# A change to a kernel

A Trainium2 kernel in raw Bass. Each change is traced through the code before it is run; then its result is given, and at the end why.

## The inputs

From the reference program:

~~~python
kernel_name = 'mk_perceiver_d2_seqx_r8_890e76'
~~~

The reference program's inputs, by name, type and shape:

~~~text
x: float32 [32, 64, 256]
ctx_512: float32 [32, 1601, 64]
L0_xattn_Wq: float32 [2048, 256]
L0_xattn_w_kc_q: float32 [16, 128, 192]
L0_xattn_w_kc_kv: float32 [16, 128, 64]
L0_xattn_W_qr: float32 [16, 192, 64]
L0_xattn_W_kr: float32 [16, 64, 64]
L0_xattn_Wo: float32 [256, 2048]
L0_attn_w_qkv: float32 [768, 256]
L0_attn_b_qkv: float32 [768]
L0_attn_w_out: float32 [256, 256]
L0_attn_b_out: float32 [256]
L0_ffn_Wr: float32 [16, 256]
L0_ffn_br: float32 [16]
L0_ffn_W1: float32 [1024, 256]
L0_ffn_W2: float32 [256, 1024]
L1_xattn_Wq: float32 [256, 256]
L1_xattn_Wkv_expand: float32 [512, 64]
L1_xattn_Wout: float32 [256, 256]
L1_attn_Wq: float32 [256, 2048]
L1_attn_bq: float32 [2048]
L1_attn_Wk: float32 [256, 128]
L1_attn_bk: float32 [128]
L1_attn_Wv: float32 [256, 128]
L1_attn_bv: float32 [128]
L1_attn_Wo: float32 [2048, 256]
L1_attn_bo: float32 [256]
L1_ffn_Wr: float32 [256, 8]
L1_ffn_We: float32 [8, 256, 256]
L1_ffn_be: float32 [8, 256]
~~~

## The kernel

This version passes the check below. Parts that the changes do not touch are left out, as marked.

~~~python
from contextlib import ExitStack
import concourse.bass as bass
from concourse import mybir
ALU = mybir.AluOpType
ACT = mybir.ActivationFunctionType
AX = mybir.AxisListType
F32 = mybir.dt.float32
F16 = mybir.dt.float16
I32 = mybir.dt.int32
P = 128
B, S, D = 32, 64, 256
L, DC = 1601, 64
H = 16
TOK = B * S
# ... lines 15 to 18 left out
QC = H * S
# ... lines 20 to 27 left out
GT = 4
NG = NT // GT
GTOK = GT * P
# ... lines 31 to 38 left out
class Steps:
    def __init__(self, engine, sem, base=0):
        self.engine, self.sem, self.base, self.n = engine, sem, base, 0
    def then(self, instruction, passed=None):
# ... lines 43 to 45 left out
        if passed:
            self.engine.sem_inc(passed, 1)
LN_STEPS = 14
def layernorm_rows(dve, steps, x_tiles, out_tiles, stats, mv, half_var, root, work, passed=None):
    n = len(x_tiles)
    for t in range(n - 1):
        dve.bn_stats(stats[:, t, :], x_tiles[t])
    steps.then(dve.bn_stats(stats[:, n - 1, :], x_tiles[n - 1]), passed)
# ... lines 54 to 57 left out
    dve.tensor_scalar(half_var[:, 0:n], v, EPS, -0.5, ALU.add, ALU.mult)
    steps.then(dve.tensor_scalar(work[:, 0:n], v, EPS, None, ALU.add))
    steps.then(dve.tensor_scalar(root[:, 0:n].bitcast(I32), work[:, 0:n].bitcast(I32), 1, None, ALU.logical_shift_right))
    steps.then(dve.tensor_scalar(root[:, 0:n].bitcast(I32), root[:, 0:n].bitcast(I32), -1.0, float(0x5F3759DF), ALU.mult, ALU.add))
    for _ in range(3):
        steps.then(dve.tensor_tensor(work[:, 0:n], root[:, 0:n], root[:, 0:n], ALU.mult))
        steps.then(dve.tensor_tensor(work[:, 0:n], work[:, 0:n], half_var[:, 0:n], ALU.mult))
        steps.then(dve.scalar_tensor_tensor(out=root[:, 0:n], in0=work[:, 0:n], scalar=1.5, in1=root[:, 0:n], op0=ALU.add, op1=ALU.mult))
    for t in range(n):
        last = dve.tensor_scalar(out_tiles[t], x_tiles[t], mv[:, t, 0:1], root[:, t:t + 1], ALU.subtract, ALU.mult)
    return last
def part_one(nc, a, x_res, ident, own, own_in):
    with ExitStack() as ctx:
        def sb(name, shape, dt=F32):
            return ctx.enter_context(nc.sbuf_tensor(name, shape, dt))
        def sem(name):
            return ctx.enter_context(nc.semaphore(name))
# ... lines 75 to 81 left out
        q_shift = [sb(f"q_shift{j}", [P, H, S], F16) for j in range(2)]
# ... lines 83 to 107 left out
        q_both = [sb(f"q_both{j}", [P, H, S], F16) for j in range(2)]
# ... lines 109 to 117 left out
        mixed = sb("mixed", [P, HH, 2, S])
# ... lines 119 to 145 left out
        spread_ready = sem("spread_ready")
# ... lines 147 to 169 left out
        def _(pool):
            def step(i, is_first, is_last):
                for j in range(2):
                    b = 2 * i + j
                    for k in range(1, KT):
# ... lines 175 to 182 left out
                        pool.tensor_tensor(sums[j][:, :, :], before[:, :, :], probs[k % RING][:, :, :], ALU.add).then_inc(sum_added, 1)
            walk(pool, lambda: None, step)
        @block.scalar
        def _(act):
            def query_copy(tile):
                for piece in range(2):
# ... lines 189 to 191 left out
                    act.activation(q_hi[:, 4 * piece:4 * piece + 4, :].rearrange("p a t -> p (a t)"), w_bank[piece][:, :], ACT.Copy).then_inc(query_high, 1)
            def key_copy(b, j, n):
                w = min(4 * P, KEYS - 512 * n)
                act.wait_ge(turned_ready, 4 * b + n + 1)
                act.activation(k_high[j][:, 512 * n:512 * n + w], w_bank[n % 2][:, 0:w], ACT.Copy).then_inc(key_high, 1)
            def double(b, j):
                act.wait_ge(rope_done, b + 1)
                act.activation(kv_pair[:, :, 1, :], kv_pair[:, :, 0, :], ACT.Copy).then_inc(doubled, 1)
            def fill_kv(b, j, first_use=False):
                if not first_use:
                    act.wait_ge(value_done, KT * (b - 1))
                act.activation(kv[j][:, :, :], kv_pair[:, :, 0, :], ACT.Copy).then_inc(kv_filled, 1)
            def shift_copy(b, j):
                for c in range(2):
                    act.wait_ge(shift_ready, 2 * b + c + 1)
                    act.activation(q_shift[j][DC:DC + 2, 8 * c:8 * c + 8, :].rearrange("p h s -> p (h s)"), w_bank[c][0:2, :], ACT.Copy).then_inc(shift_placed, 1)
# ... lines 208 to 215 left out
            def step(i, is_first, is_last):
                for j in range(2):
# ... lines 218 to 221 left out
                    for u in range(UNITS):
# ... lines 223 to 232 left out
                        act.activation(probs[k % RING][:, half, :], s_bank[u % 2][:, :], ACT.Exp).then_inc(exp_done, 1)
# ... lines 234 to 245 left out
                    act.activation(held[:, :], v_bank[:, :], ACT.Copy).then_inc(held_done, 1)
            walk(act, first, step)
        @block.vector
        def _(dve):
            def rope(b, j):
# ... lines 251 to 258 left out
                dve.tensor_tensor(kv_pair[:, :, 0, :], kv_pair[:, :, 0, :], turned[:, :, :], ALU.add).then_inc(rope_done, 1)
            def query_lows(tile):
                for piece in range(2):
# ... lines 262 to 264 left out
                    dve.tensor_tensor(lo, w_bank[piece][:, :], hi, ALU.subtract).then_inc(query_low, 1)
            def stack(b, j):
# ... lines 267 to 269 left out
                for e in range(2):
                    src = slice(DC * e, DC * e + DC)
                    dve.tensor_copy(q_both[j][0:DC, e::2, :], q_hi[src, :, S * j:S * j + S])
                    dve.tensor_copy(q_shift[j][0:DC, e::2, :], q_hi[src, :, S * j:S * j + S])
                    last = dve.tensor_copy(q_both[j][DC:P, e::2, :], q_lo[src, :, S * j:S * j + S])
                last.then_inc(stacked, 1)
            def key_lows(b, j):
                for n in range(4):
                    w = min(4 * P, KEYS - 512 * n)
                    dve.wait_ge(key_high, 4 * b + n + 1)
                    dve.tensor_tensor(k_low[j][0:DC, 512 * n:512 * n + w], w_bank[n % 2][0:DC, 0:w], k_high[j][0:DC, 512 * n:512 * n + w], ALU.subtract).then_inc(key_low, 1)
            def chunk(b, n):
                dve.wait_ge(chunk_ready, MAXES * b + n + 1)
                dve.tensor_reduce(maxes[:, n // NCH, n % NCH:n % NCH + 1], m_bank[n % MR][:, 0:CH], AX.X, ALU.max).then_inc(chunk_max, 1)
            def shift(b):
                dve.wait_ge(chunk_max, MAXES * (b + 1))
                dve.tensor_reduce(neg_max[:, :], maxes[:, :, :], AX.X, ALU.max, negate=True).then_inc(max_steps, 1)
# ... lines 287 to 289 left out
                dve.tensor_tensor(neg_max2[:, :, 1], neg_max[:, :], neg_max2[:, :, 0], ALU.subtract).then_inc(shift_known, 1)
# ... lines 291 to 293 left out
            def normalise(b, j, tile):
                dve.wait_ge(spread_ready, b + 1)
# ... lines 296 to 300 left out
            def add_out(tile):
                dve.wait_ge(out_ready, tile + 1)
                xt = x_res[:, bass.ds(tile, 1), :].rearrange("p a d -> p (a d)")
                dve.tensor_tensor(xt, w_bank[0][:, 0:D], xt, ALU.add).then_inc(x_added, 1)
# ... lines 305 to 344 left out
        def _(pe):
# ... lines 346 to 374 left out
            def score(b, j, u):
                t, half = divmod(u, 2)
                keys = slice(P * t, P * t + P)
                cols = slice(8 * half, 8 * half + 8)
                pe.matmul(s_bank[u % 2][:, :], k_high[j][:, keys], q_both[j][:, cols, :].rearrange("p h s -> p (h s)"), start=True, stop=False)
                pe.matmul(s_bank[u % 2][:, :], k_low[j][:, keys], q_shift[j][:, cols, :].rearrange("p h s -> p (h s)"), start=False, stop=True).then_inc(score_ready, 1)
            def values(b, j, t):
                for half in range(2):
                    last = pe.matmul(v_bank[DC * half:DC * half + DC, :], kv[j][:, t, :], probs[t % RING][:, half, :],
                                     start=(t == 0), stop=(t == KT - 1))
                last.then_inc(value_done, 1)
# ... lines 386 to 390 left out
            def spread_inverse(b):
# ... lines 392 to 394 left out
                last.then_inc(spread_ready, 1)
# ... lines 396 to 417 left out
            def step(i, is_first, is_last):
                for j in range(2):
# ... lines 420 to 424 left out
                    for u in range(UNITS):
# ... lines 426 to 448 left out
                        if u % 2 == 1 and t >= 1:
# ... lines 450 to 454 left out
                            values(b, j, t - 1)
# ... lines 456 to 477 left out
                    values(b, j, KT - 1)
# ... lines 479 to 483 left out
def fold(nc, a, x_res, ident, to_query, to_out, y_cols, load_ahead):
    HG = 8
    with ExitStack() as ctx:
        def sb(name, shape, dt=F32):
            return ctx.enter_context(nc.sbuf_tensor(name, shape, dt))
        def sem(name):
            return ctx.enter_context(nc.semaphore(name))
# ... lines 491 to 504 left out
        bank = [ctx.enter_context(nc.psum_tensor(f"fold_bank{k}", [P, 512], F32)) for k in range(8)]
# ... lines 506 to 524 left out
        def _(sp):
            def load_x(g):
                tiles = slice(GT * g, GT * g + GT)
                sp.dma_start(x_res[:, tiles, :], a["x"].rearrange("(t p) d -> p t d", p=P)[:, tiles, :]).then_inc(x_in[g], 16)
# ... lines 529 to 597 left out
        def _(act):
            def job(n):
                act.wait_ge(job_ready, n + 1)
                src = bank[n % FB][0:dests[n].shape[0], :]
                act.activation(dests[n], src.rearrange("p (h d) -> p h d", d=dests[n].shape[-1]), ACT.Copy).then_inc(job_copied, 1)
            def cols(g):
                for c in range(2):
                    act.wait_ge(cols_ready, 2 * g + c + 1)
                    act.activation(y_cols[:, c, GTOK * g:GTOK * g + GTOK], bank[FB + (2 * g + c) % 4][:, :], ACT.Copy).then_inc(cols_copied, 1)
            for n in range(6):
                job(n)
            cols(0)
            for n in range(6, 10):
                job(n)
            for g in range(1, NG):
                cols(g)
# ... lines 614 to 626 left out
PARTS = 5
NB0, TOP0 = 16, 4
NE, TOP1 = 8, 2
HF = 1024
HC = HF // P
HD = D // H
HPC = P // HD
PV = 2 * HD + 2
SM = GT * 2
# ... lines 636 to 641 stand in the diff
    steps.then(dve.tensor_tensor(diff, logits.unsqueeze(2).broadcast_to(shape), logits.unsqueeze(3).broadcast_to(shape), ALU.subtract))
    steps.then(dve.scalar_tensor_tensor(out=order.rearrange("p t i j -> p t (i j)"), in0=diff.rearrange("p t i j -> p t (i j)"), scalar=0.0,
                                        in1=tri.unsqueeze(1).broadcast_to([P, GT, n * n]), op0=ALU.is_equal, op1=ALU.mult))
    steps.then(dve.scalar_tensor_tensor(out=flat[1], in0=flat[0], scalar=0.0, in1=flat[1], op0=ALU.is_gt, op1=ALU.add))
    steps.then(dve.tensor_reduce(rank, order, AX.X, ALU.add))
    steps.then(dve.tensor_scalar(keep, rank, top - 0.5, None, ALU.is_lt))
def part_two(nc, a, out_dram, x_res, ident, own):
    with ExitStack() as ctx:
        def sb(name, shape, dt=F32):
            return ctx.enter_context(nc.sbuf_tensor(name, shape, dt))
        def sem(name):
            return ctx.enter_context(nc.semaphore(name))
# ... lines 654 to 658 left out
        w2 = sb("w2", [P, HC, D])
        x_wq = sb("x_wq", [P, 2, D])
        x_wk = sb("x_wk", [DC, D])
        x_wv = sb("x_wv", [DC, D])
        x_wo = sb("x_wo", [P, 2, D])
        router1 = sb("router1", [P, 2, NE])
        experts = sb("experts", [P, 2, NE, D])
        expert_b = sb("expert_b", [NE, D])
        block_mask = sb("block_mask", [P, P])
        causal = sb("causal", [P, S])
        head_mask = sb("head_mask", [P, HPC])
        pair_mask = sb("pair_mask", [P, D])
        tri0 = sb("tri0", [P, NB0 * NB0])
        tri1 = sb("tri1", [P, NE * NE])
        spread = sb("spread", [NB0, HC, P], F16)
        att_vo = [sb(f"att{s}_vo", [P, 2, D]) for s in range(2)]
        att_row = [sb(f"att{s}_row", [P, D]) for s in range(2)]
        bank = [ctx.enter_context(nc.psum_tensor(f"bank{k}", [P, 512], F32)) for k in range(8)]
        loads = {
            "att0_in": [(att_w[0][:, :, :, :], "att0_w"), (att_b[0][:, :], "att0_b"), (block_mask[:, :], "block_mask")],
            "ffn_in": [(router0[:, :, :], "router0"), (router0_b[:, :], "router0_b"), (tri0[:, :], "tri0"), (w1[:, :, :], "w1"), (spread[:, :, :], "spread"), (w2[:, :, :], "w2")],
            "cross_in": [(x_wq[:, :, :], "x_wq"), (x_wk[:, :], "x_wk"), (x_wv[:, :], "x_wv"), (head_mask[:, :], "head_mask"), (pair_mask[:, :], "pair_mask"),
# ... lines 681 to 691 left out
        fold_values(nc, bank, own, att_vo, att_row, load_weights)
        y = [sb(f"y2_{r}", [P, GT, D]) for r in range(2)]
        yt = sb("yt", [P, 2, GTOK])
# ... lines 695 to 700 left out
        vals = sb("vals", [P, GT, D])
# ... lines 702 to 711 left out
        keep = sb("keep", [P, GT, NB0])
        keep_t = sb("keep_t", [NB0, GTOK], F16)
        hidden = own["wo1"][:, :, :].rearrange("p (c a) d -> p c (a d)", c=HC)
        ctx_first = sb("ctx_first", [DC, 2 * GT, 2, S])
        xq = sb("xq", [P, 2, GTOK])
# ... lines 717 to 724 stand in the diff
        xo = vals
        xot = xq
        top = sb("top", [P, GT])
        gate = sb("gate", [P, GT, NE])
        gsum = sb("gsum", [P, GT])
        ginv = sb("ginv", [P, GT])
        gate_t = sb("gate_t", [NE, GTOK])
# ... lines 732 to 734 left out
        rows_ready = sem("rows2_ready")
        cols_ready = sem("cols2_ready")
        cols_copied = sem("cols2_copied")
        bias_added = sem("bias_added")
        lin_ready = sem("lin_ready")
# ... lines 740 to 745 stand in the diff
        att_turned = sem("att_turned")
        att_turned_copied = sem("att_turned_copied")
        att_mixed = sem("att_mixed")
        att_x = sem("att_x")
        x_new = sem("x_new")
# ... lines 751 to 754 left out
        gelu_done = sem("gelu_done")
        keep_turned = sem("keep_turned")
        keep_copied = sem("keep_copied")
        spread_ready = sem("spread_ready")
        hidden_masked = sem("hidden_masked")
        ffn_ready = sem("ffn_ready")
        first_in = sem("first_in")
        pair_v_const = sem("pair_v_const")
        xq_ready = sem("xq_ready")
        xk_ready = sem("xk_ready")
        xv_ready = sem("xv_ready")
        xq_copied = sem("xq_copied")
        xk1_copied = sem("xk1_copied")
# ... lines 768 to 772 left out
        xs_max = sem("xs_max")
        xs_shifted = sem("xs_shifted")
        xp_done = sem("xp_done")
        xpt_ready = sem("xpt_ready")
        xpt_copied = sem("xpt_copied")
# ... lines 778 to 784 left out
        logits1_ready = sem("logits1_ready")
        gate_steps = sem("gate_steps")
        gate_shifted = sem("gate_shifted")
        gate_exp = sem("gate_exp")
# ... lines 789 to 794 stand in the diff
        block = ctx.enter_context(nc.Block())
        SCALE = [float(D) ** -0.5, 1.0 / P]
        def x_tile(g, t):
            return x_res[:, bass.ds(g * GT + t, 1), :].rearrange("p a d -> p (a d)")
        def x_tiles(g, t, n):
            return x_res[:, bass.ds(g * GT + t, n), :].rearrange("p a d -> p (a d)")
        @block.sync
        def _(sp):
            def load(g):
                sp.dma_start(ctx_first[:, :, :, :], a["ctx_first"][:, bass.ds(g * 2 * GT, 2 * GT), :, :]).then_inc(first_in, 16)
            def step(i, ahead):
                for r in range(2):
                    if ahead or r == 0:
                        sp.wait_ge(xv_ready, 4 * (2 * i + r) + 4)
                        load(2 * i + r + 1)
                for r in range(2):
                    g = 2 * i + r
                    sp.wait_ge(x_new, 2 * PARTS * i + 2 * PARTS - 1 + r)
                    sp.dma_start(out_dram[bass.ds(g * GTOK, GTOK), :].rearrange("(t p) d -> p t d", p=P), x_res[:, bass.ds(g * GT, GT), :]).then_inc(stored, 16)
            sp.dma_start(pair_v[:, :, :, :], a["pair_v"]).then_inc(pair_v_const, 16)
# ... lines 815 to 820 left out
        def _(pool):
            with pool.Fori(0, NG // 2) as i:
                def add_row(s, r):
                    pool.wait_ge(rows_ready, 2 * PARTS * i + 6 * s + r + 1)
                    pool.sem_inc(pool_passed, 1)
                    rows = x_res[:, bass.ds((2 * i + r) * GT, GT), :]
                    pool.tensor_tensor(rows, rows, att_row[s][:, :].unsqueeze(1).broadcast_to([P, GT, D]), ALU.add).then_inc(bias_added, 1)
                def cross_attention(g):
                    wait_in(pool, "cross_in")
                    pool.wait_ge(xk1_copied, g + 1)
                    pool.tensor_tensor(wide_k[1][:, :, :, :], xk1[:, :].rearrange("p (b s) -> p b s", s=S).unsqueeze(2).broadcast_to([P, 2 * GT, HPC, S]),
# ... lines 832 to 838 stand in the diff
                    cross_attention(2 * i + r)
                for r in range(2):
                    add_row(1, r)
        @block.scalar
        def _(act):
            with act.Fori(0, NG // 2) as i:
                def cols(n):
                    for c in range(2):
                        act.wait_ge(cols_ready, 2 * n + c + 1)
                        act.activation(yt[:, c, :], bank[c][:, :], ACT.Copy).then_inc(cols_copied, 1)
                def attention(s, r):
                    n = 4 * i + 2 * s + r
                    cols(2 * PARTS * i + 6 * s + r)
                    lins = 4 - 2 * s
                    if r == 0:
                        wait_in(act, f"att{s}_in")
                    before = 12 * i + (8 + 2 * r if s else 4 * r)
# ... lines 856 to 864 stand in the diff
                    last.then_inc(att_exp, 1)
                    act.wait_ge(att_turned, n + 1)
                    act.activation(att_pt[:, :], bank[1][:, :], ACT.Copy).then_inc(att_turned_copied, 1)
                def feed_forward(r):
                    g = 2 * i + r
                    cols(2 * PARTS * i + 2 + r)
# ... lines 871 to 894 stand in the diff
                    g = 2 * i + r
                    cols(2 * PARTS * i + 8 + r)
                    act.wait_ge(gate_shifted, g + 1)
                    act.activation(gate[:, :, :], gate[:, :, :], ACT.Exp).then_inc(gate_exp, 1)
                    act.wait_ge(gate_turned, g + 1)
                    act.activation(gate_t[:, :], bank[7][0:NE, :], ACT.Copy).then_inc(gate_copied, 1)
# ... lines 901 to 911 left out
        def _(dve):
            square = "p (t i j) -> p t i j"
            with dve.Fori(0, NG // 2) as i:
                def normalised(part, r):
                    n = 2 * PARTS * i + 2 * part + r
                    g = 2 * i + r
                    if part > 0:
                        dve.wait_ge(x_new, n - 1)
                    dve.sem_inc(dve_passed, 1)
# ... lines 921 to 923 left out
                def normalise_other(part, r):
                    if r == 0:
                        normalised(part, 1)
                    elif part + 1 < PARTS:
                        normalised(part + 1, 0)
                def attention(s, r):
# ... lines 930 to 933 left out
                        wait_in(dve, "att0_in")
                    dve.wait_ge(att_ready, n + 1)
                    steps = Steps(dve, att_steps, ATT_STEPS * n)
                    steps.then(dve.tensor_tensor(masked[:, :, :], bank[0][:, :].rearrange("p (t k) -> p t k", t=GT),
# ... lines 938 to 943 stand in the diff
                    for t in range(GT):
                        if t % 2 == 0:
                            dve.wait_ge(att_mixed, 2 * n + t // 2 + 1)
                        last = dve.scalar_tensor_tensor(out=x_tile(g, t), in0=bank[2 + t // 2][:, D * (t % 2):D * (t % 2) + D], scalar=att_inv[:, t:t + 1],
                                                        in1=x_tile(g, t), op0=ALU.mult, op1=ALU.add)
                    last.then_inc(x_new, 1)
                def feed_forward(r):
# ... lines 951 to 956 left out
                    lsteps.then(dve.tensor_tensor(logits[:, :, :], bank[2][:, 0:GT * NB0].rearrange("p (t n) -> p t n", n=NB0),
                                                  router0_b[:, :].unsqueeze(1).broadcast_to([P, GT, NB0]), ALU.add))
                    rank_below(dve, Steps(dve, rank_steps, RANK_STEPS * (4 * i + r)), logits[:, :, :], NB0, tri0[:, :],
                               diff[:, :].rearrange(square, t=GT, i=NB0), order[:, :].rearrange(square, t=GT, i=NB0),
                               rank[:, :, :], keep[:, :, :], TOP0)
                    for c in range(HC):
                        dve.wait_ge(spread_ready, HC * g + c + 1)
# ... lines 964 to 970 stand in the diff
                    g = 2 * i + r
                    normalise_other(2, r)
# ... lines 973 to 984 stand in the diff
                        dve.wait_ge(xo_ready, 2 * GT * g + 2 * t + 2)
                        pv = bank[6 + t % 2][:, 0:HPC * PV].rearrange("p (a v) -> p a v", v=PV)
                        dve.reciprocal(xinv[:, t, :].rearrange("p (a e) -> p a e", e=2), pv[:, :, 2 * HD:PV]).then_inc(xinv_done, 1)
                        dve.wait_ge(xinv_done, GT * g + t + 1)
                        for e in range(2):
                            last = dve.tensor_tensor(xo[:, t, :].rearrange("p (a e d) -> p a e d", e=2, d=HD)[:, :, e, :], pv[:, :, HD * e:HD * e + HD],
                                                     xinv[:, t, e::2].unsqueeze(2).broadcast_to([P, HPC, HD]), ALU.mult)
# ... lines 992 to 1005 stand in the diff
                    dve.tensor_copy(xot[:, 1, :], bank[1][:, :]).then_inc(xot_by_dve, 1)
                    for k in range(2):
                        dve.wait_ge(xout_ready, 2 * g + k + 1)
                        last = dve.tensor_tensor(x_tiles(g, 2 * k, 2), bank[2 + k][:, :], x_tiles(g, 2 * k, 2), ALU.add)
                    last.then_inc(x_new, 1)
                def mix_experts(r):
# ... lines 1012 to 1017 left out
                    lg = logits[:, :, 0:NE]
                    steps.then(dve.tensor_copy(lg, bank[2][:, 0:GT * NE].rearrange("p (t n) -> p t n", n=NE)))
                    steps.then(dve.tensor_reduce(top[:, :], lg, AX.X, ALU.max))
                    dve.tensor_tensor(gate[:, :, :], lg, top[:, :].unsqueeze(2).broadcast_to([P, GT, NE]), ALU.subtract).then_inc(gate_shifted, 1)
                    n2 = GT * NE * NE
                    rank_below(dve, Steps(dve, rank_steps, RANK_STEPS * (4 * i + 2 + r)), lg, NE, tri1[:, :],
                               diff[:, 0:n2].rearrange(square, t=GT, i=NE), order[:, 0:n2].rearrange(square, t=GT, i=NE),
                               rank[:, :, 0:NE], keep[:, :, 0:NE], TOP1)
                    dve.wait_ge(gate_exp, g + 1)
                    steps.then(dve.tensor_tensor(gate[:, :, :], gate[:, :, :], keep[:, :, 0:NE], ALU.mult))
                    steps.then(dve.tensor_reduce(gsum[:, :], gate[:, :, :], AX.X, ALU.add))
                    steps.then(dve.reciprocal(ginv[:, :], gsum[:, :]))
                    steps.then(dve.tensor_tensor(gate[:, :, :], gate[:, :, :], ginv[:, :].unsqueeze(2).broadcast_to([P, GT, NE]), ALU.mult))
                    for t in range(GT):
                        for e in range(NE):
                            m = NE * t + e
                            if e % 2 == 0:
                                dve.wait_ge(expert_ready, GT * NE // 2 * g + m // 2 + 1)
                            if e > 0:
# ... lines 1037 to 1047 stand in the diff
                for r in range(2):
                    feed_forward(r)
                for r in range(2):
                    cross_attention(r)
                for r in range(2):
# ... lines 1053 to 1055 left out
        @block.tensor
        def _(pe):
            with pe.Fori(0, NG // 2) as i:
                def tile(t):
                    return slice(P * t, P * t + P)
# ... lines 1061 to 1073 stand in the diff
                    lins = 4 - 2 * s
                    if r == 0:
                        wait_in(pe, f"att{s}_in")
                    for c in range(lins):
# ... lines 1078 to 1100 stand in the diff
                            last.then_inc(att_mixed, 1)
                def feed_forward(r):
                    g = 2 * i + r
                    cols(1, r)
                    if r == 0:
                        wait_in(pe, "ffn_in")
                    for t in range(GT):
                        for k in range(2):
                            last = pe.matmul(bank[2][:, NB0 * t:NB0 * t + NB0], yt[:, k, tile(t)], router0[:, k, :], start=(k == 0), stop=(k == 1))
                    last.then_inc(logits0_ready, 1)
                    def hidden_chunk(c):
                        if c >= 2:
                            pe.wait_ge(gelu_done, HC * g + c - 1)
                        for k in range(2):
                            last = pe.matmul(bank[3 + c % 2][:, :], w1[:, k, P * c:P * c + P], yt[:, k, :], start=(k == 0), stop=(k == 1))
# ... lines 1116 to 1161 stand in the diff
                                pe.wait_ge(xs_masked, SM * g + n - 1)
                            for b2 in range(2):
# ... lines 1164 to 1179 stand in the diff
                                pe.wait_ge(xo_done, GT * g + t - 1)
                            for a2 in range(4):
                                pair = 4 * c + a2
                                for b2 in range(2):
                                    last = pe.matmul(bank[6 + t % 2][S * b2:S * b2 + S, PV * pair:PV * pair + PV], xpt[m % 2][:, a2, S * b2:S * b2 + S],
                                                     pair_v[:, 2 * t + b2, pair, :], start=True, stop=True)
# ... lines 1186 to 1198 left out
                def mix_experts(r):
                    g = 2 * i + r
                    cols(4, r)
                    if r == 0:
                        wait_in(pe, "experts_in")
                    for t in range(GT):
                        for k in range(2):
                            last = pe.matmul(bank[2][:, NE * t:NE * t + NE], yt[:, k, tile(t)], router1[:, k, :], start=(k == 0), stop=(k == 1))
                    last.then_inc(logits1_ready, 1)
                    for t in range(GT):
                        for e2 in range(NE // 2):
                            if t > 0:
                                pe.wait_ge(expert_added, GT * NE * g + NE * (t - 1) + 2 * e2 + 2)
                            for k in range(2):
                                last = pe.matmul(bank[3 + e2][:, :], yt[:, k, tile(t)], experts[:, k, 2 * e2:2 * e2 + 2, :].rearrange("p e d -> p (e d)"),
                                                 start=(k == 0), stop=(k == 1))
                            last.then_inc(expert_ready, 1)
                        if t == 0:
                            pe.wait_ge(gate_steps, GATE_STEPS * g + GATE_STEPS)
                            for t1 in range(GT):
                                last = pe.transpose(bank[7][0:NE, tile(t1)], gate[:, t1, :], ident[:, :])
# ... lines 1220 to 1223 left out
                            last.then_inc(gate_bias_ready, 1)
# ... lines 1225 to 1242 left out
def fold_values(nc, bank, own, att_vo, att_row, load_weights):
    with ExitStack() as ctx:
        def sb(name, shape, dt=F32):
            return ctx.enter_context(nc.sbuf_tensor(name, shape, dt))
        def sem(name):
            return ctx.enter_context(nc.semaphore(name))
# ... lines 1249 to 1273 left out
        def _(act):
            for s in range(2):
                act.wait_ge(joined, 2 * s + 1)
                act.activation(att_vo[s][:, :, :].rearrange("p k d -> p (k d)"), bank[2 * s][:, :], ACT.Copy).then_inc(joined_copied, 1)
        @block.vector
        def _(dve):
            dve.tensor_reduce(wo1_sum[:, :], wo1[:, :, :].rearrange("p h d -> p d h"), AX.X, ALU.add).then_inc(heads_summed, 1)
            for s, bo in enumerate((bo0, bo1)):
                dve.wait_ge(joined, 2 * s + 2)
                dve.tensor_tensor(att_row[s][:, :], bank[2 * s + 1][:, 0:D], bo[:, :], ALU.add).then_inc(rows_made, 1)
# ... lines 1284 to 1291 left out
def _layouts(i):
# ... lines 1293 to 1307 left out
    q_rows = np.zeros((P - DC, H, S), np.float16)
    q_rows[2] = 1
    out = {
        "x": i["x"].reshape(TOK, D), "ctx": i["ctx_512"],
        "cos": cos, "sin": sin, "k_rows": k_rows.reshape(P - DC, KEYS), "q_rows": q_rows,
        "pick": np.broadcast_to(np.eye(QT, dtype=f)[None], (P, QT, QT)),
# ... lines 1314 to 1322 left out
    tri = lambda n: np.broadcast_to((np.arange(n)[None, :] < np.arange(n)[:, None]).astype(f).reshape(1, n * n), (P, n * n))
    rows = lambda v: np.broadcast_to(v[None, :], (P, v.shape[0]))
    chunks = lambda w: w.reshape(2, P, -1).transpose(1, 0, 2)
    spread = np.zeros((NB0, HC, P), np.float16)
    spread[(np.arange(HF) // (HF // NB0)), np.arange(HF) // P, np.arange(HF) % P] = 1
    pair_v = np.zeros((P, 2 * GT, HPC, PV), f)
    pair_v[:S, :, :, 2 * HD] = 1
    pair_v[S:, :, :, 2 * HD + 1] = 1
    w_qkv, b_qkv = i["L0_attn_w_qkv"], i["L0_attn_b_qkv"]
    first = i["ctx_512"][:, :S, :].transpose(2, 0, 1)
    out |= {
# ... lines 1334 to 1337 left out
        "bv0": np.broadcast_to(b_qkv[2 * D:].reshape(2, P).T[:, :, None], (P, 2, P)), "bo0": rows(i["L0_attn_b_out"]),
        "wv1": i["L1_attn_Wv"].T, "wo1": i["L1_attn_Wo"].reshape(H, P, D).transpose(1, 0, 2),
        "bv1": np.broadcast_to(i["L1_attn_bv"][:, None], (P, P)), "bo1": rows(i["L1_attn_bo"]),
        "router0": chunks(i["L0_ffn_Wr"].T), "router0_b": rows(i["L0_ffn_br"]),
        "w1": chunks(i["L0_ffn_W1"].T), "w2": i["L0_ffn_W2"].T.reshape(HC, P, D).transpose(1, 0, 2),
        "x_wq": chunks(i["L1_xattn_Wq"].T), "x_wk": i["L1_xattn_Wkv_expand"][:D].T, "x_wv": i["L1_xattn_Wkv_expand"][D:].T,
        "x_wo": chunks(i["L1_xattn_Wout"].T),
        "router1": chunks(i["L1_ffn_Wr"]), "experts": i["L1_ffn_We"].reshape(NE, 2, P, D).transpose(2, 1, 0, 3), "expert_b": i["L1_ffn_be"],
        "block_mask": np.where((tok[:, None] // S) == (tok[None, :] // S), 0.0, -1e30).astype(f),
        "causal": np.where(np.arange(S)[None, :] <= (tok % S)[:, None], 0.0, -1e30).astype(f),
        "head_mask": ((tok[:, None] // HD) == np.arange(HPC)[None, :]).astype(f),
        "pair_mask": ((np.arange(D)[None, :] // HD % 2) == (tok[:, None] // S)).astype(f),
        "tri0": tri(NB0), "tri1": tri(NE), "spread": spread, "pair_v": pair_v,
        "ctx_first": np.stack([first, first], axis=2),
    }
    return {k: c(v) for k, v in out.items()}
def kernel(**inputs):
# ... lines 1355 to 1366 left out
    return r.results[0]["out"].reshape(B, S, D)
~~~

## The check

Each version is built for the chip and then run in the instruction-level simulator with its race detector on. The run must end, and the outputs must be finite and agree with the reference within bounds. A version can fail by a data race, a semaphore race, a deadlock, NaN or inf, wrong values, a read of memory that it has not written, or a refusal by the build. The simulator fills memory that was never written with NaN and refuses most reads of bytes that still belong to an earlier tile.

## Change 1, to the kernel above

~~~diff
--- before.py
+++ after.py
@@ -636,6 +636,9 @@
 RANK_STEPS = 5
 ATT_STEPS = 4
 GATE_STEPS = 6
+FFN_BANKS = (2, 3, 4, 7)
+XV_BANKS = (7, 2, 3, 4)
+XR = 3
 def rank_below(dve, steps, logits, n, tri, diff, order, rank, keep, top):
     shape = [P, GT, n, n]
     flat = [t.rearrange("p t i j -> p (t i j)") for t in (diff, order)]
@@ -717,8 +720,8 @@
         xk1 = sb("xk1", [P, GTOK])
         wide_k = [sb(f"wide_k{c}", [P, 2 * GT, HPC, S]) for c in range(2)]
         pair_v = sb("pair_v", [P, 2 * GT, HPC, PV])
-        xs = [sb(f"xs{k}", [P, HPC, S]) for k in range(2)]
-        xmax = sb("xmax", [P, 2, HPC])
+        xs = [sb(f"xs{k}", [P, HPC, S]) for k in range(XR)]
+        xmax = sb("xmax", [P, XR, HPC])
         xp = [sb(f"xp{k}", [P, HPC * S]) for k in range(2)]
         xpt = [sb(f"xpt{k}", [P, 4, P]) for k in range(2)]
         xinv = sb("xinv", [P, GT, H])
@@ -740,6 +743,7 @@
         lin_copied = sem("lin_copied")
         vals_ready = sem("vals_ready")
         vals_copied = sem("vals_copied")
+        vals_by_dve = sem("vals_by_dve")
         att_ready = sem("att_ready")
         att_steps = sem("att_steps")
         att_exp = sem("att_exp")
@@ -789,6 +793,7 @@
         gate_turned = sem("gate_turned")
         gate_copied = sem("gate_copied")
         gate_bias_ready = sem("gate_bias_ready")
+        gate_bias_added = sem("gate_bias_added")
         expert_ready = sem("expert_ready")
         expert_added = sem("expert_added")
         stored = sem("stored")
@@ -832,7 +837,7 @@
                                        head_mask[:, :].unsqueeze(1).unsqueeze(3).broadcast_to([P, 2 * GT, HPC, S]), ALU.mult).then_inc(wide1_done, 1)
                     for n in range(SM):
                         pool.wait_ge(xs_max, SM * g + n + 1)
-                        pool.tensor_tensor(xs[n % 2][:, :, :], xs[n % 2][:, :, :], xmax[:, n % 2, :].unsqueeze(2).broadcast_to([P, HPC, S]), ALU.subtract).then_inc(xs_shifted, 1)
+                        pool.tensor_tensor(xs[n % XR][:, :, :], xs[n % XR][:, :, :], xmax[:, n % XR, :].unsqueeze(2).broadcast_to([P, HPC, S]), ALU.subtract).then_inc(xs_shifted, 1)
                 for r in range(2):
                     add_row(0, r)
                 for r in range(2):
@@ -856,9 +861,8 @@
                     for c in range(lins):
                         act.wait_ge(lin_ready, before + c + 1)
                         act.activation(lin[:, c, :], bank[2 + c][:, :], ACT.Identity, bias=att_b[s][:, c:c + 1]).then_inc(lin_copied, 1)
-                    for k in range(2):
-                        act.wait_ge(vals_ready, 2 * n + k + 1)
-                        act.activation(vals[:, 2 * k:2 * k + 2, :].rearrange("p t d -> p (t d)"), bank[6 + k][:, :], ACT.Copy).then_inc(vals_copied, 1)
+                    act.wait_ge(vals_ready, 2 * n + 1)
+                    act.activation(vals[:, 0:2, :].rearrange("p t d -> p (t d)"), bank[6][:, :], ACT.Copy).then_inc(vals_copied, 1)
                     act.wait_ge(att_steps, ATT_STEPS * n + 3)
                     for t in range(GT):
                         last = act.activation(att_p[:, t, :], masked[:, t, :], ACT.Exp, bias=att_shift[:, t:t + 1], scale=SCALE[s], accum_out=att_sum[:, t:t + 1])
@@ -871,24 +875,24 @@
                     for c in range(HC):
                         act.wait_ge(hidden_ready, HC * g + c + 1)
                         act.activation(hidden[:, c, :], bank[3 + c % 2][:, :], ACT.Gelu).then_inc(gelu_done, 1)
-                        if c == HC - 1:
+                        if c == HC - 2:
                             act.wait_ge(keep_turned, g + 1)
                             act.activation(keep_t[:, :], bank[7][0:NB0, :], ACT.Copy).then_inc(keep_copied, 1)
                 def cross_attention(r):
                     g = 2 * i + r
+                    act.wait_ge(xk_ready, 2 * g + 2)
+                    act.activation(xk1[:, :], bank[6][:, :], ACT.Copy).then_inc(xk1_copied, 1)
                     cols(2 * PARTS * i + 4 + r)
                     for c in range(2):
                         act.wait_ge(xq_ready, 2 * g + c + 1)
-                        act.activation(xq[:, c, :], bank[2 + c][:, :], ACT.Copy).then_inc(xq_copied, 1)
-                    act.wait_ge(xk_ready, 2 * g + 2)
-                    act.activation(xk1[:, :], bank[5][:, :], ACT.Copy).then_inc(xk1_copied, 1)
-                    for n in range(SM + 1):
+                        act.activation(xq[:, c, :], bank[c][:, :], ACT.Copy).then_inc(xq_copied, 1)
+                    for n in range(SM + 2):
+                        if n >= 2:
+                            act.wait_ge(xpt_ready, SM * g + n - 1)
+                            act.activation(xpt[n % 2][:, :, :].rearrange("p a q -> p (a q)"), bank[4 + n % 2][:, :], ACT.Copy).then_inc(xpt_copied, 1)
                         if n < SM:
                             act.wait_ge(xs_shifted, SM * g + n + 1)
-                            act.activation(xp[n % 2][:, :], xs[n % 2][:, :, :].rearrange("p h s -> p (h s)"), ACT.Exp, scale=float(HD) ** -0.5).then_inc(xp_done, 1)
-                        if n >= 1:
-                            act.wait_ge(xpt_ready, SM * g + n)
-                            act.activation(xpt[(n - 1) % 2][:, :, :].rearrange("p a q -> p (a q)"), bank[4 + (n - 1) % 2][:, :], ACT.Copy).then_inc(xpt_copied, 1)
+                            act.activation(xp[n % 2][:, :], xs[n % XR][:, :, :].rearrange("p h s -> p (h s)"), ACT.Exp, scale=float(HD) ** -0.5).then_inc(xp_done, 1)
                     act.wait_ge(xot_ready, 2 * g + 1)
                     act.activation(xot[:, 0, :], bank[0][:, :], ACT.Copy).then_inc(xot_by_act, 1)
                 def mix_experts(r):
@@ -938,6 +942,8 @@
                                                  block_mask[:, :].unsqueeze(1).broadcast_to([P, GT, P]), ALU.add))
                     steps.then(dve.tensor_reduce(att_shift[:, :], masked[:, :, :], AX.X, ALU.max, negate=True))
                     steps.then(dve.tensor_scalar(att_shift[:, :], att_shift[:, :], SCALE[s], None, ALU.mult))
+                    dve.wait_ge(vals_ready, 2 * n + 2)
+                    dve.tensor_copy(vals[:, 2:4, :].rearrange("p t d -> p (t d)"), bank[7][:, :]).then_inc(vals_by_dve, 1)
                     dve.wait_ge(att_exp, n + 1)
                     steps.then(dve.reciprocal(att_inv[:, :], att_sum[:, :]))
                     dve.wait_ge(bias_added, n + 1)
@@ -964,7 +970,7 @@
                         dve.wait_ge(gelu_done, HC * g + c + 1)
                         dve.tensor_tensor(hidden[:, c, :], bank[5 + c % 2][:, :], hidden[:, c, :], ALU.mult).then_inc(hidden_masked, 1)
                     dve.wait_ge(ffn_ready, g + 1)
-                    for t, k in enumerate((0, 1, 2, 7)):
+                    for t, k in enumerate(FFN_BANKS):
                         last = dve.tensor_tensor(x_tile(g, t), bank[k][:, 0:D], x_tile(g, t), ALU.add)
                     last.then_inc(x_new, 1)
                 def cross_attention(r):
@@ -973,12 +979,12 @@
                     if r == 0:
                         wait_in(dve, "cross_in")
                     dve.wait_ge(xk_ready, 2 * g + 1)
-                    dve.tensor_tensor(wide_k[0][:, :, :, :], bank[4][:, :].rearrange("p (b s) -> p b s", s=S).unsqueeze(2).broadcast_to([P, 2 * GT, HPC, S]),
+                    dve.tensor_tensor(wide_k[0][:, :, :, :], bank[5][:, :].rearrange("p (b s) -> p b s", s=S).unsqueeze(2).broadcast_to([P, 2 * GT, HPC, S]),
                                       head_mask[:, :].unsqueeze(1).unsqueeze(3).broadcast_to([P, 2 * GT, HPC, S]), ALU.mult).then_inc(wide0_done, 1)
                     for k in range(4):
                         dve.wait_ge(xv_ready, 4 * g + k + 1)
                         for b2 in range(2):
-                            last = dve.tensor_tensor(pair_v[:, 2 * k + b2, :, 0:2 * HD], bank[(6 + k) % 8][:, D * b2:D * b2 + D].rearrange("p (a d) -> p a d", a=HPC),
+                            last = dve.tensor_tensor(pair_v[:, 2 * k + b2, :, 0:2 * HD], bank[XV_BANKS[k]][:, D * b2:D * b2 + D].rearrange("p (a d) -> p a d", a=HPC),
                                                      pair_mask[:, :].rearrange("p (a d) -> p a d", a=HPC), ALU.mult)
                         last.then_inc(pair_v_done, 1)
                     def finish(t):
@@ -992,14 +998,14 @@
                         last.then_inc(xo_done, 1)
                     for n in range(SM):
                         dve.wait_ge(xs_ready, SM * g + n + 1)
-                        if n >= 2:
-                            dve.wait_ge(xp_done, SM * g + n - 1)
-                        dve.tensor_tensor(xs[n % 2][:, :, :], bank[2 + n % 2][:, :].rearrange("p (h s) -> p h s", s=S),
+                        if n >= XR:
+                            dve.wait_ge(xp_done, SM * g + n - XR + 1)
+                        dve.tensor_tensor(xs[n % XR][:, :, :], bank[2 + n % 2][:, :].rearrange("p (h s) -> p h s", s=S),
                                           causal[:, :].unsqueeze(1).broadcast_to([P, HPC, S]), ALU.add).then_inc(xs_masked, 1)
                         dve.wait_ge(xs_masked, SM * g + n + 1)
-                        dve.tensor_reduce(xmax[:, n % 2, :], xs[n % 2][:, :, :], AX.X, ALU.max).then_inc(xs_max, 1)
-                        if n >= 4 and n % 2 == 0:
-                            finish(n // 2 - 2)
+                        dve.tensor_reduce(xmax[:, n % XR, :], xs[n % XR][:, :, :], AX.X, ALU.max).then_inc(xs_max, 1)
+                        if n >= 5 and n % 2 == 1:
+                            finish((n - 5) // 2)
                     finish(GT - 2)
                     finish(GT - 1)
                     dve.wait_ge(xot_ready, 2 * g + 2)
@@ -1037,11 +1043,15 @@
                                 dve.wait_ge(expert_added, GT * NE * g + m)
                             dve.scalar_tensor_tensor(out=x_tile(g, t), in0=bank[3 + e // 2][:, D * (e % 2):D * (e % 2) + D], scalar=gate[:, t, e:e + 1],
                                                      in1=x_tile(g, t), op0=ALU.mult, op1=ALU.add).then_inc(expert_added, 1)
+                        if t == 0:
+                            dve.wait_ge(expert_added, GT * NE * g + NE)
+                            dve.wait_ge(gate_bias_ready, g + 1)
+                            for k in range(2):
+                                last = dve.tensor_tensor(x_tiles(g, 2 * k, 2), bank[k][:, :], x_tiles(g, 2 * k, 2), ALU.add)
+                            last.then_inc(gate_bias_added, 1)
+                            dve.wait_ge(gate_bias_added, g + 1)
                     dve.wait_ge(expert_added, GT * NE * (g + 1))
-                    dve.wait_ge(gate_bias_ready, g + 1)
-                    for k in range(2):
-                        last = dve.tensor_tensor(x_tiles(g, 2 * k, 2), bank[k][:, :], x_tiles(g, 2 * k, 2), ALU.add)
-                    last.then_inc(x_new, 1)
+                    dve.sem_inc(x_new, 1)
                 normalised(0, 0)
                 for r in range(2):
                     attention(0, r)
@@ -1061,13 +1071,13 @@
                 def cols(part, r):
                     n = 2 * PARTS * i + 2 * part + r
                     pe.wait_ge(rows_ready, n + 1)
-                    if part + r > 0:
-                        pe.wait_ge(x_new, n)
                     for c in range(2):
                         for t in range(GT):
                             last = pe.transpose(bank[c][:, tile(t)], y[r][:, t, P * c:P * c + P], ident[:, :])
                         last.then_inc(cols_ready, 1)
                     pe.wait_ge(cols_copied, 2 * n + 2)
+                    if part + r > 0:
+                        pe.wait_ge(x_new, n)
                 def attention(s, r):
                     n = 4 * i + 2 * s + r
                     cols(3 * s, r)
@@ -1078,23 +1088,26 @@
                         for k in range(2):
                             last = pe.matmul(bank[2 + c][:, :], att_w[s][:, k, c, :], yt[:, k, :], start=(k == 0), stop=(k == 1))
                         last.then_inc(lin_ready, 1)
-                    for t in range(GT):
-                        for k in range(2):
-                            last = pe.matmul(bank[6 + t // 2][:, D * (t % 2):D * (t % 2) + D], yt[:, k, tile(t)], att_vo[s][:, k, :], start=(k == 0), stop=(k == 1))
-                        if t % 2:
-                            last.then_inc(vals_ready, 1)
+                    def values(tiles):
+                        for t in tiles:
+                            for k in range(2):
+                                last = pe.matmul(bank[6 + t // 2][:, D * (t % 2):D * (t % 2) + D], yt[:, k, tile(t)], att_vo[s][:, k, :], start=(k == 0), stop=(k == 1))
+                        last.then_inc(vals_ready, 1)
+                    values((0, 1))
                     pe.wait_ge(lin_copied, 12 * i + (8 + 2 * r if s else 4 * r) + lins)
                     parts = lins // 2
                     for t in range(GT):
                         for k in range(parts):
                             last = pe.matmul(bank[0][:, tile(t)], lin[:, k, tile(t)], lin[:, parts + k, tile(t)], start=(k == 0), stop=(k == parts - 1))
                     last.then_inc(att_ready, 1)
+                    values((2, 3))
                     pe.wait_ge(att_exp, n + 1)
                     for t in range(GT):
                         last = pe.transpose(bank[1][:, tile(t)], att_p[:, t, :], ident[:, :])
                     last.then_inc(att_turned, 1)
                     pe.wait_ge(att_turned_copied, n + 1)
-                    pe.wait_ge(vals_copied, 2 * n + 2)
+                    pe.wait_ge(vals_copied, n + 1)
+                    pe.wait_ge(vals_by_dve, n + 1)
                     for t in range(GT):
                         last = pe.matmul(bank[2 + t // 2][:, D * (t % 2):D * (t % 2) + D], att_pt[:, tile(t)], vals[:, t, :], start=True, stop=True)
                         if t % 2:
@@ -1116,46 +1129,50 @@
                         last.then_inc(hidden_ready, 1)
                     def hidden_out(c):
                         pe.wait_ge(hidden_masked, HC * g + c + 1)
-                        for t, k in enumerate((0, 1, 2, 7)):
+                        for t, k in enumerate(FFN_BANKS):
                             last = pe.matmul(bank[k][:, 0:D], hidden[:, c, tile(t)], w2[:, c, :], start=(c == 0), stop=(c == HC - 1))
                         if c == HC - 1:
                             last.then_inc(ffn_ready, 1)
-                    for c in range(HC):
+                    def spread_blocks(c):
+                        pe.matmul(bank[5 + c % 2][:, :], spread[:, c, :], keep_t[:, :], start=True, stop=True).then_inc(spread_ready, 1)
+                    for c in range(HC - 1):
                         hidden_chunk(c)
                     pe.wait_ge(rank_steps, RANK_STEPS * (4 * i + r) + RANK_STEPS)
                     for t in range(GT):
                         last = pe.transpose(bank[7][0:NB0, tile(t)], keep[:, t, :], ident[:, :])
                     last.then_inc(keep_turned, 1)
+                    hidden_chunk(HC - 1)
                     pe.wait_ge(keep_copied, g + 1)
+                    for c in range(2):
+                        spread_blocks(c)
+                    pe.wait_ge(gelu_done, HC * g + HC)
                     for c in range(HC):
-                        if c >= 2:
-                            pe.wait_ge(hidden_masked, HC * g + c - 1)
-                        pe.matmul(bank[5 + c % 2][:, :], spread[:, c, :], keep_t[:, :], start=True, stop=True).then_inc(spread_ready, 1)
-                        if c >= 1:
-                            hidden_out(c - 1)
-                    hidden_out(HC - 1)
+                        hidden_out(c)
+                        if c + 2 < HC:
+                            spread_blocks(c + 2)
                 def cross_attention(r):
                     g = 2 * i + r
-                    cols(2, r)
                     if r == 0:
                         wait_in(pe, "cross_in")
+                    pe.wait_ge(first_in, 16 * g + 16)
+                    for c in range(2):
+                        pe.matmul(bank[5 + c][:, :], x_wk[:, P * c:P * c + P], ctx_first[:, :, 0, :], start=True, stop=True).then_inc(xk_ready, 1)
+                    pe.wait_ge(x_new, 2 * PARTS * i + 4 + r)
+                    for k in range(4):
+                        for b2 in range(2):
+                            last = pe.matmul(bank[XV_BANKS[k]][:, D * b2:D * b2 + D], ctx_first[:, 2 * k + b2, :, :].rearrange("p e s -> p (e s)"), x_wv[:, :],
+                                             start=True, stop=True)
+                        last.then_inc(xv_ready, 1)
+                    cols(2, r)
                     for c in range(2):
                         for k in range(2):
-                            last = pe.matmul(bank[2 + c][:, :], x_wq[:, k, P * c:P * c + P], yt[:, k, :], start=(k == 0), stop=(k == 1))
+                            last = pe.matmul(bank[c][:, :], x_wq[:, k, P * c:P * c + P], yt[:, k, :], start=(k == 0), stop=(k == 1))
                         last.then_inc(xq_ready, 1)
-                    pe.wait_ge(first_in, 16 * g + 16)
-                    for c in range(2):
-                        pe.matmul(bank[4 + c][:, :], x_wk[:, P * c:P * c + P], ctx_first[:, :, 0, :], start=True, stop=True).then_inc(xk_ready, 1)
-                    for k in range(4):
-                        for b2 in range(2):
-                            last = pe.matmul(bank[(6 + k) % 8][:, D * b2:D * b2 + D], ctx_first[:, 2 * k + b2, :, :].rearrange("p e s -> p (e s)"), x_wv[:, :],
-                                             start=True, stop=True)
-                        last.then_inc(xv_ready, 1)
                     pe.wait_ge(xq_copied, 2 * g + 2)
                     pe.wait_ge(wide0_done, g + 1)
                     pe.wait_ge(wide1_done, g + 1)
                     pe.wait_ge(pair_v_done, 4 * g + 4)
-                    for n in range(SM + 2):
+                    for n in range(SM + 3):
                         if n < SM:
                             t, c = divmod(n, 2)
                             if n >= 2:
@@ -1164,16 +1181,16 @@
                                 last = pe.matmul(bank[2 + n % 2][S * b2:S * b2 + S, :], xq[:, c, P * t + S * b2:P * t + S * b2 + S],
                                                  wide_k[c][:, 2 * t + b2, :, :].rearrange("p h s -> p (h s)"), start=True, stop=True)
                             last.then_inc(xs_ready, 1)
-                        if 1 <= n <= SM:
-                            m = n - 1
+                        if 2 <= n <= SM + 1:
+                            m = n - 2
                             pe.wait_ge(xp_done, SM * g + m + 1)
                             if m >= 2:
                                 pe.wait_ge(xpt_copied, SM * g + m - 1)
                             for a2 in range(4):
                                 last = pe.transpose(bank[4 + m % 2][:, tile(a2)], xp[m % 2][:, tile(a2)], ident[:, :])
                             last.then_inc(xpt_ready, 1)
-                        if n >= 2:
-                            m = n - 2
+                        if n >= 3:
+                            m = n - 3
                             t, c = divmod(m, 2)
                             pe.wait_ge(xpt_copied, SM * g + m + 1)
                             if t >= 2 and c == 0:
~~~

### Trace

1. Hunks in order.
 - Constants: FFN_BANKS (2,3,4,7), XV_BANKS (7,2,3,4), XR=3.
 - `xs` becomes three tiles and `xmax` [P,3,8]; semaphores `vals_by_dve` and `gate_bias_added` are new.
 - Pool indexes xs and xmax by n % 3.
 - ACT attention copies bank 6 only; DVE copies bank 7 into `vals[:, 2:4, :]`.
 - ACT takes the keep copy at c == 6; the xk1 copy comes first and from bank 6; xq comes from banks 0/1; the exp/xpt loop is one trip longer.
 - DVE: FFN banks, wide_k[0] from bank 5, XV_BANKS, xs ring, `finish` later, gate bias added after t == 0, `sem_inc(x_new)`.
 - PE: x_new wait after the transposes in `cols`; `values` split; spread two ahead; xk and xv before `cols(2, r)`; xpt lag 2, pv lag 3.

2. Space and legality. HPC = 128/16 = 8, so one xs tile is 8*64*4 = 2048 bytes per partition and xmax grows by 32. The total cannot be formed, and the growth is small. The DVE copy of bank 7 is fp32 PSUM to SBUF, which is allowed. Each wide_k, pair_v and gate-bias instruction takes one PSUM input, the other from SBUF.

3. Attention, n=0. PE issues lins into banks 2..5, then `values((0, 1))` gives vals_ready=1; after att_ready, `values((2, 3))` gives 2. ACT waits 2n+1=1, DVE waits 2n+2=2. For n=5: 11 and 12. PE then waits vals_copied n+1 and vals_by_dve n+1, one increment each per attention. Could it hang? DVE needs `values((2, 3))`, which PE issues before `pe.wait_ge(att_exp, n + 1)`; ACT needs only the first half. No cycle. The WAR on `vals` (also `xo`): earlier readers are PE matmuls or transposes preceding this vals_ready; the Trainium skill's tensor page says MATMULs complete in program order.

4. `cols` now transposes into banks 0/1 before the x_new wait. Who may still read these banks?
 - After attention: bank 0 is read by DVE's masking add, before att_steps 3, before att_exp, which PE awaited; bank 1 by ACT, awaited as att_turned_copied.
 - After feed_forward: FFN_BANKS leaves out 0 and 1, so only cols_copied matters, already awaited.
 - After cross attention: bank 0 is read for xot_by_act, bank 1 for xot_by_dve. PE's output matmul consumes xot; its waits are in left-out lines 1186 to 1198, which the change does not touch. For `cols(2, 1)`, the earlier explicit `pe.wait_ge(x_new, 2 * PARTS * i + 4 + r)` covers both.
 - After mix_experts: banks 0/1 hold the gate bias. DVE reads them after t=0, then waits gate_bias_added. PE at t=2, e2=0 waits expert_added 32g+8+2 = 32g+10, reached only after the bias reads. Closed.
 - yt, written earlier by ACT, is read only by PE matmuls that precede cols_ready.

5. `cols(0, 0)` in a later trip has no x_new wait. Are banks 3..6 still being read for experts t=3 when lin or values matmuls write them? rows_ready for that n comes from `normalised(0, 0)`, which DVE reaches after `dve.wait_ge(expert_added, GT * NE * (g + 1))`. PE waits that rows_ready, so the reads are over.

6. Feed-forward. PE runs chunks 0..6, rank wait, keep transposes into bank 7, chunk 7. ACT after gelu 6 waits keep_turned; PE needs only gelu_done 5 for chunk 6 and 6 for chunk 7, so no cycle. Bank 7's earlier contents: vals read (vals_by_dve awaited), or the previous FFN output (x_new awaited). Spreads 0 and 1 go to banks 5 and 6; `hidden_out(c)` waits hidden_masked c+1 before `spread_blocks(c + 2)`, so bank 5+c%2 has been read. The last trips: hidden_out(5) then spread 7; hidden_out(6) and (7) without. Outputs in 3 and 4 start after gelu_done 8; bank 2's logits were read before hidden_masked 1; bank 7 after keep_copied. The accumulation groups stay open over c, but only 5 and 6 get other starts meanwhile, so no has_written bit of theirs is cleared.

7. Cross attention entry. xk writes banks 5 and 6 before x_new. For r=0 their last readers are DVE's masking, awaited as hidden_masked 8. For r=1, bank 5 is xpt odd, awaited through xpt_copied for m=7; bank 6 holds pv of t=2, whose reading DVE ends before xo_done, needed by the xo transposes in left-out lines. xv in 7,2,3,4 follows the x_new wait: r=0 needs 10i+4 (second FFN), r=1 needs 10i+5. Both are incremented by DVE without needing the new xk. ACT waits xk_ready first, and PE issues it before cols, so ACT reaches `cols` in time. xk1's and wide_k's old readers end before this xk_ready, because PE awaited wide1_done and ran the old score matmuls earlier. `load` waits xv_ready, after both readers of ctx_first.

8. xq in banks 0/1 follows cols_copied; xs banks 2/3 follow pair_v_done; xpt banks 4/5 follow pair_v_done and wide0_done; pv banks 6/7 follow wide1_done (xk1 copied) and pair_v_done.

9. The loop. PE n=0,1: scores only. n=2: scores wait xs_masked 1, xpt 0 waits xp_done 1. n=3: xpt 1, pv 0 waits xpt_copied 1. ACT n=2 waits xpt_ready 1, copies bank 4 into xpt[0], then exp 2 overwrites xp[0], whose reader xpt 0 was just awaited. xpt[0] for m=2 is written after xpt_ready 3 (PE n=4); pv 0 was PE n=3. At n=10, pv 7; ACT's last trip n=9 awaits xpt_ready 8. DVE n=3 waits xp_done 1, so xs[0] and xmax slot 0 are free; n=7 waits 5, slot 1, last held by n=4. Across g, DVE's finish(3) depends on all exps.

10. Could `finish` deadlock PE? pv of t=2 is m=4, PE n=7, waiting xo_done 1; DVE finishes 0 at n=5, needing xo_ready 2 (m=1, PE n=4). t=3 at PE n=9 waits xo_done 2; DVE finish(1) at n=7 needs m=3, PE n=6. Finishes 2 and 3 follow. All progress.

11. Experts. Before the bias add, DVE waits expert_added 32g+8, so tile 0 is settled; then it waits gate_bias_ready, which PE posts after t=0 matmuls and gate_steps 6 (six `steps.then` printed). PE needs nothing of t=1 first. Tile 1's e=0 has no `expert_added` wait, but `dve.wait_ge(gate_bias_added, g + 1)` orders it. Is `dve.sem_inc(x_new, 1)` too early, since a sequencer increment tracks dispatch only (the PSUM page of the Trainium skill)? The preceding expert_added wait counts completions of every add, so it is not. The previous engine-side x_new was awaited in `normalised(4, 1)`.

12. No fault was found. The riskiest access is the early write of banks 0/1 in `cols` after mix_experts, closed by `pe.wait_ge(expert_added, ...)` at t=2. The residue is in left-out waits of xo_done and xot. The forecast is a pass.

Verdict before the run: it passes the check (chance of passing: 90 in 100).

### Result

The version passed the check.

## Why change 1 passed

A near version failed with a data race:

~~~text
PsumBankConflict: PSUM bank conflict (core 0): DVE READ(bank4) and the earlier PE WRITE(bank4) both use PSUM bank 4, partitions 0-31, and nothing orders them: the earlier instruction is PE instruction #5346 and engine DVE is only synchronized with PE instructions through #5345.
Prior Instruction I-7116 :  PE Matmult wait:S[first_in]>=R[PE_tmp_7113] out=[dt.float32@bank4_set:[[512, 128], [1, 512]]] in=[dt.float32@ctx_first_set:[[1024, 64], [128, 8], [1, 64]], dt.float32@x_wk_set:[[256, 64], [1, 128]]] start_tensor_calc=True stop_tensor_calc=True tile_size=(64, 128) tile_position=(0, 0)  update:S[xk_ready]++1
[cut]
~~~

From that version to this one:

~~~diff
--- before.py
+++ after.py
@@ -638,5 +638,5 @@
 GATE_STEPS = 6
 FFN_BANKS = (2, 3, 4, 7)
-XV_BANKS = (6, 7, 2, 3)
+XV_BANKS = (7, 2, 3, 4)
 XR = 3
 def rank_below(dve, steps, logits, n, tri, diff, order, rank, keep, top):
@@ -882,5 +882,5 @@
                     g = 2 * i + r
                     act.wait_ge(xk_ready, 2 * g + 2)
-                    act.activation(xk1[:, :], bank[5][:, :], ACT.Copy).then_inc(xk1_copied, 1)
+                    act.activation(xk1[:, :], bank[6][:, :], ACT.Copy).then_inc(xk1_copied, 1)
                     cols(2 * PARTS * i + 4 + r)
                     for c in range(2):
@@ -980,5 +980,5 @@
                         wait_in(dve, "cross_in")
                     dve.wait_ge(xk_ready, 2 * g + 1)
-                    dve.tensor_tensor(wide_k[0][:, :, :, :], bank[4][:, :].rearrange("p (b s) -> p b s", s=S).unsqueeze(2).broadcast_to([P, 2 * GT, HPC, S]),
+                    dve.tensor_tensor(wide_k[0][:, :, :, :], bank[5][:, :].rearrange("p (b s) -> p b s", s=S).unsqueeze(2).broadcast_to([P, 2 * GT, HPC, S]),
                                       head_mask[:, :].unsqueeze(1).unsqueeze(3).broadcast_to([P, 2 * GT, HPC, S]), ALU.mult).then_inc(wide0_done, 1)
                     for k in range(4):
@@ -1157,5 +1157,5 @@
                     pe.wait_ge(first_in, 16 * g + 16)
                     for c in range(2):
-                        pe.matmul(bank[4 + c][:, :], x_wk[:, P * c:P * c + P], ctx_first[:, :, 0, :], start=True, stop=True).then_inc(xk_ready, 1)
+                        pe.matmul(bank[5 + c][:, :], x_wk[:, P * c:P * c + P], ctx_first[:, :, 0, :], start=True, stop=True).then_inc(xk_ready, 1)
                     pe.wait_ge(x_new, 2 * PARTS * i + 4 + r)
                     for k in range(4):
~~~

The riskiest move is hoisting the xk matmuls above `pe.wait_ge(x_new, 2 * PARTS * i + 4 + r)`. For r=0 they follow `hidden_out(7)` while DVE may still be adding the FFN output from `FFN_BANKS = (2, 3, 4, 7)`.

What keeps this right is `pe.matmul(bank[5 + c][:, :], x_wk...)`. Banks 5 and 6 last held spread blocks, whose DVE reads PE has already awaited through `hidden_masked`. The xv matmuls, which do reuse 7, 2, 3 and 4, stand after the x_new wait. For r=1, `xpt_copied` covers bank 5; bank 6's last wait is in left-out lines.

The near version wrote `bank[4 + c]`. Its message names an xk matmul (`x_wk_set`, `update:S[xk_ready]++1`) writing bank 4, with DVE synchronized only through #5345, just before #5346. The DVE instruction is not named. It is likely the FFN add of `bank[4]`, guarded only by `ffn_ready`: the wide_k read waits for the xk_ready of that very matmul.

Before change 1 the same `bank[4 + c]` line was safe: it stood after `cols(2, r)`, which waited for x_new, and the FFN output lay in banks 0, 1, 2 and 7.

Deciding rule, from the message and the skill's PSUM page: two engines may not touch one bank and quadrant unordered.

The trace in hindsight. The forecast was right. One sentence of step 2 is too wide: it gives each wide_k instruction a PSUM input, but Pool makes `wide_k[1]` from `xk1`, which is in SBUF; nothing rested on it. Step 7 decided it: for r=0 it closed banks 5 and 6 with hidden_masked 8, a wait that covers their last readers, which bank 4 lacked in the near version, and it placed xv after the x_new wait. The closing step instead named the transposes into banks 0/1 after `mix_experts` as riskiest; that access is closed by expert_added 32g+10, as counted.

Steps 4 and 7 rest on left-out lines for the xot and xo_done waits, and step 5 on the left-out increment of rows_ready. The pass settles those for the simulator's run; on a chip they are not run.

To carry over. When matmuls are hoisted above a wait, list for each PSUM bank they write the last reader on another engine, and find a wait still ahead of them that covers it. A bank list changed in the same edit, like `FFN_BANKS` here, must be checked against the hoisted writes.
